# A change to a kernel

A Trainium2 kernel in raw Bass. Each change is traced through the code before it is run; then its result is given, and at the end why.

## The inputs

From the reference program:

~~~python
kernel_name = 'mk_lm_tower_d1_tok_ids768_r4_43e9fb'
~~~

The reference program's inputs, by name, type and shape:

~~~text
x: int32 [64, 128]
L0_tok_weight: float32 [50257, 192]
L0_attn_gate1: float32 []
L0_attn_in_proj_w: float32 [1030, 192]
L0_attn_conv_w: float32 [640, 4]
L0_attn_conv_b: float32 [640]
L0_attn_dt_bias: float32 [6]
L0_attn_A_log: float32 [6]
L0_attn_D: float32 [6]
L0_attn_norm_w: float32 [384]
L0_attn_out_proj_w: float32 [192, 384]
L0_ffn_Wsc: float32 [192, 4]
L0_ffn_bsc: float32 [4]
L0_ffn_W1c: float32 [4, 192, 768]
L0_ffn_b1c: float32 [4, 768]
L0_ffn_W2c: float32 [4, 768, 192]
L0_ffn_b2c: float32 [4, 192]
L0_ffn_Wsu: float32 [192, 4]
L0_ffn_bsu: float32 [4]
L0_ffn_W1u: float32 [4, 192, 768]
L0_ffn_b1u: float32 [4, 768]
L0_ffn_W2u: float32 [4, 768, 192]
L0_ffn_b2u: float32 [4, 192]
~~~

## The kernel

This version passes the check below. Parts that the changes do not touch are left out, as marked.

~~~python
from contextlib import ExitStack
import concourse.bass as bass
# ... lines 3 to 8 stand in the diff
ds = bass.ds
P = 128
SEQS, L = 64, 128
NT = SEQS * L
D = 192
DB = D - P
GS = 4
NG = SEQS // GS
# ... lines 17 to 22 left out
F = 768
FC = F // P
FH = F // 2
NE = 4
CAP = NT // NE
LIST = NT
# ... lines 29 to 36 stand in the diff
CREDIT = 1
MAGIC = 12582912.0
QMAX, QEPS, LNEPS = 127.0, 1e-8, 1e-5
NO_SLOT = 40000.0
STEPS = dict(quant=4, clip=4, tap=10, dt0=1, soft=12, ssd=4, h1=2, pick1=2, pick2=11, find=6)
def wait(eng, sem, value):
    if not (isinstance(value, int) and value <= 0):
        eng.wait_ge(sem, value)
def wait_apart(eng, sem, value, marks):
    if not (isinstance(value, int) and value <= 0):
        eng.wait_ge(sem, value)
        if not isinstance(value, int):
            eng.sem_inc(marks, 1)
class Chain:
    def __init__(self, eng, sem, turn, steps):
        self.eng, self.sem, self.base, self.steps, self.n = eng, sem, turn * steps, steps, 0
    def __call__(self, ins, marks=None):
        self.n += 1
        ins.then_inc(self.sem, 1)
        if marks is None:
            self.eng.wait_ge(self.sem, self.base + self.n)
        else:
            wait_apart(self.eng, self.sem, self.base + self.n, marks)
# ... lines 60 to 74 left out
def build(nc, A, out):
    with ExitStack() as ctx:
        def sb(name, shape, dt=F32, c=ctx):
            return c.enter_context(nc.sbuf_tensor(name, shape, dt))
        def sem(name):
            return ctx.enter_context(nc.semaphore(name))
# ... lines 81 to 83 left out
        list_c = nc.dram_tensor("list_c", [NLIST, 1], I32, kind="Internal").ap()
        list_u = nc.dram_tensor("list_u", [NLIST, 1], I32, kind="Internal").ap()
        out_rows = out.rearrange("b l c -> (b l) c")
        ident = sb("ident", [P, P])
        ones = sb("ones", [P, P])
        le = sb("le", [P, P])
        lt = sb("lt", [P, P])
# ... lines 91 to 95 left out
        xids = sb("xids", [P, SEQS + GS], I32)
        w4 = sb("w4", [P, NE])
        conf = sb("conf", [P, SEQS])
        ohc = sb("ohc", [P, SEQS, NE])
# ... lines 100 to 115 stand in the diff
        cw, cb = sb("cw", [P, XT, TAPS], c=a), sb("cb", [P, XT], c=a)
        wo = sb("wo", [P, ZT, D], c=a)
        nw, dskip = sb("nw", [P, ZT], c=a), sb("dskip", [P, ZT], c=a)
        dtb, nega = sb("dtb", [P, HEADS], c=a), sb("nega", [P, HEADS], c=a)
# ... lines 120 to 148 left out
        oh = sb("oh", [P, GS, 2, NE], c=a)
        m8, e8, s8 = (sb(n, [P, GS, 2], c=a) for n in ("m8", "e8", "s8"))
        dst = sb("dst", [P, GS, NE], c=a)
        dest = sb("dest", [P, GS], c=a)
# ... lines 153 to 161 stand in the diff
        zero = sb("zero", [P, SEQS])
        drop = sb("drop", [P, SEQS])
        slotf = sb("slotf", [P, SEQS])
        slot4, tok4 = sb("slot4", [P, 2, GS], I32), sb("tok4", [P, 2, GS], I32)
# ... lines 166 to 177 stand in the diff
        s_idx = sem("gather_index")
        s_gath = [sem(f"gathered{p}") for p in range(2)]
        s_ve, s_rstd, s_xn, s_hx = sem("var1"), sem("rstd1_s"), sem("xn_s"), sem("hx_s")
        s_tr1, s_xt = sem("transposed1"), sem("xt_s")
        s_mm, s_ci, s_cv, s_xbc, s_z = sem("projected"), sem("conv_started"), sem("conv_done"), sem("xbc_s"), sem("z_s")
        s_zc = sem("z_copied")
        s_nm2, s_nr2 = sem("mean_times_rstd"), sem("shift2_s")
        s_dtp, s_dab, s_u, s_dt = sem("dt_projected"), sem("dt_abs"), sem("dt_exp"), sem("dt_s")
        s_sl, s_sg, s_e, s_cx, s_xd, s_m, s_yp, s_yd, s_y2 = (sem(n) for n in (
            "seg_left", "seg_sums", "decays", "cb_and_x", "xd_s", "mixed", "y_product", "y_read", "y_gated"))
        s_sq, s_sqa, s_ssq, s_ms, s_rs, s_o, s_h1, s_ve2, s_rstd2, s_xn2 = (sem(n) for n in (
            "y_squared", "y_squares_added", "y_sums", "mean_square", "rms", "out_product", "h1_s", "var2", "rstd2_s", "xn2_s"))
        s_tr2, s_x2t, s_rt, s_d, s_el, s_oh, s_pf, s_dest = (sem(n) for n in (
            "transposed2", "x2t_s", "routers", "logits", "router_exp", "one_hot", "prefixes", "dest_s"))
        s_st = [sem(f"stored{p}") for p in range(2)]
        s_sc = [sem(f"listed{p}") for p in range(2)]
        c_pool, c_sqa = sem("pool_chain"), sem("chain_squares")
        ch = {n: sem(f"chain_{n}") for n in STEPS}
        s_cmp, s_cnt, s_tab, s_slot = sem("compared"), sem("counted"), sem("tiles_listed"), sem("slots_found")
        s_s4 = sem("slot_copied")
# ... lines 198 to 236 stand in the diff
            eng.dma_start(b2_[:, :], b2).then_inc(done, 16)
        def experts_sp(sp, m):
            sp.wait_ge(s_tab, m + 1)
            if m == 0:
                sp.wait_ge(s_fill, 48)
                for p in range(2):
                    sp.wait_ge(s_sc[p], 64 * (NG // 2))
# ... lines 244 to 254 stand in the diff
            for dst_, src in (
                (xids[:, 0:SEQS], A["x_t"]), (win_a[:, :], A["w_in"][0:P, :]), (win_b[:, :], A["w_in"][P:D, :]),
                (cw[:, :, :], A["conv_w"].rearrange("(m p) k -> p m k", p=P)),
                (cb[:, :], A["conv_b"]),
# ... lines 259 to 263 left out
            ):
                sp.dma_start(dst_, src).then_inc(s_wa, 16)
            sp.wait_ge(s_const, 1)
# ... lines 267 to 273 stand in the diff
                    sp.wait_ge(s_xn2, g + 1)
                    sp.dma_start(hr_by_seq[:, ds(GS * g, GS), :], hr[:, (u + 1) % 2, :, :]).then_inc(s_st[(u + 1) % 2], 16)
            pipeline(sp, body)
# ... lines 277 to 279 left out
        def _(pool):
            chain = [0]
            def link(ins):
                chain[0] += 1
                ins.then_inc(c_pool, 1)
                pool.wait_ge(c_pool, chain[0])
# ... lines 286 to 298 left out
            for s_ in (s_oh, s_el, s_dest, s_scd, *s_st):
                pool.sem_inc(s_, CREDIT)
# ... lines 301 to 303 left out
            def gather(g, u):
                p = u % 2
                wait_apart(pool, s_ve, g - 1, marks_pool)
                nc.gpsimd.tensor_copy(gidx[:, p, :], xids[:, ds(GS * g, GS)]).then_inc(s_idx, 1)
                wait_apart(pool, s_idx, g + 1, marks_pool)
                for j in range(GS):
                    nc.gpsimd.indirect_dma_start(
                        out=gath[:, p, j, :], out_offset=None, in_=A["table"][:, :],
                        in_offset=bass.IndirectOffsetOnAxis(ap=gidx[:, p, j:j + 1], axis=0)).then_inc(s_gath[p], 16)
            def body(i, u):
                g1, g2, g3, g4, g5 = stages(i, u)
                def seg_left(g, p, j):
                    wait_apart(pool, s_dt, g + 1, marks_pool)
                    wait_apart(pool, s_sg, GS * g + j - 1, marks_pool)
# ... lines 318 to 320 left out
                def gate_y(j):
# ... lines 322 to 324 left out
                    if j == 0:
                        wait_apart(pool, s_z, g3 + 1, marks_pool)
                        wait_apart(pool, s_zc, ZT * (g3 + 1), marks_pool)
                    wait_apart(pool, s_yd, GS * g3 + j + 1, marks_pool)
# ... lines 329 to 337 left out
                if g4 is not None:
                    wait_apart(pool, s_ms, g4 + 1, marks_pool)
# ... lines 340 to 342 left out
                if g1 is not None:
                    wait_apart(pool, s_ve, g1 + 1, marks_pool)
                    nc.gpsimd.tensor_tensor(rstd1[:, u % 2, :], ve1[:, u % 2, :], neghalf[:, :], ALU.pow).then_inc(s_rstd, 1)
                    wait_apart(pool, s_rstd, g1 + 1, marks_pool)
                    wait_apart(pool, s_tr1, 2 * g1, marks_pool)
# ... lines 348 to 354 left out
                if g1 is not None:
                    wait_apart(pool, s_xn, g1 + 1, marks_pool)
                    wait_apart(pool, s_h1, 2 * (g1 - 3), marks_pool)
# ... lines 358 to 361 left out
                if g4 is not None:
                    wait_apart(pool, s_ve2, g4 + 1, marks_pool)
                    nc.gpsimd.tensor_tensor(rstd2[:, :], ve2[:, :], neghalf[:, :], ALU.pow).then_inc(s_rstd2, 1)
                    wait_apart(pool, s_rstd2, g4 + 1, marks_pool)
                    nc.gpsimd.tensor_tensor(nm2[:, :], mv2[:, :, 0], rstd2[:, :], ALU.mult).then_inc(s_nm2, 1)
                    wait_apart(pool, s_nm2, g4 + 1, marks_pool)
# ... lines 368 to 371 left out
                if g5 is not None:
                    p = u % 2
                    wait_apart(pool, s_dest, CREDIT + g5 + 1, marks_pool)
                    for j in range(GS):
                        nc.gpsimd.indirect_dma_start(
                            out=list_c[:, :], out_offset=bass.IndirectOffsetOnAxis(ap=desti[:, p, j:j + 1], axis=0),
                            in_=toki[:, p, j:j + 1], in_offset=None).then_inc(s_sc[p], 16)
                if g5 is not None:
                    wait_apart(pool, s_sc[u % 2], 64 * (earlier(i, u, 4) + 1), marks_pool)
                    pool.sem_inc(s_scd, 1)
            gather(0, 0)
            wait_apart(pool, s_fill, 48, marks_pool)
            pipeline(pool, body)
            def list_dropped(i, p):
                wait_apart(pool, s_su[p], 64 * i, marks_pool)
                g = 2 * i + p
                nc.gpsimd.tensor_copy(slot4[:, p, :], slot_u[:, ds(GS * g, GS)])
                nc.gpsimd.tensor_copy(tok4[:, p, :], tok[:, ds(GS * g, GS)]).then_inc(s_s4, 1)
                wait_apart(pool, s_s4, g + 1, marks_pool)
                for j in range(GS):
                    nc.gpsimd.indirect_dma_start(
                        out=list_u[:, :], out_offset=bass.IndirectOffsetOnAxis(ap=slot4[:, p, j:j + 1], axis=0),
                        in_=tok4[:, p, j:j + 1], in_offset=None,
# ... lines 395 to 441 stand in the diff
        def _(act):
            act.wait_ge(s_wa, n_wa)
            nc.scalar.activation(nega[:, :], nega[:, :], ACT.Exp).then_inc(s_pe_, 1)
            nc.scalar.activation(gate[:, :], gate[:, :], ACT.Exp, scale=-1.0).then_inc(s_sig, 1)
            def body(i, u):
# ... lines 447 to 455 left out
                def start(m):
# ... lines 457 to 465 left out
                    elif m == XT:
                        nc.scalar.copy(zs[:, p, m - XT, :], mm[m % 2][:, :]).then_inc(s_zc, 1)
                    else:
                        nc.scalar.activation(zs[:, p, m - XT, :], mm[m % 2][:, :], ACT.Silu).then_inc(s_zc, 1)
# ... lines 470 to 477 left out
                def from_tp(g, k, half):
                    rows = (P, DB)[half]
                    if g is None:
                        return
                    if k == 2:
                        act.wait_ge(s_tr2, 2 * g + half + 1)
                        wait(act, s_rt, g)
                        nc.scalar.copy((x2t_a, x2t_b)[half][:, :], tp[0:rows, :]).then_inc(s_x2t, 1)
                    else:
                        act.wait_ge(s_tr1, 2 * g + half + 1)
                        wait(act, s_mm, (XT + ZT) * (g - 1))
                        nc.scalar.copy((xt_a, xt_b)[half][:, u % 2, :], tp[0:rows, :]).then_inc(s_xt, 1)
# ... lines 490 to 518 left out
                if g4 is not None:
                    p = (u + 1) % 2
                    act.wait_ge(s_nr2, g4 + 1)
                    for j in range(GS):
                        last = nc.scalar.activation(hr[:, p, j, D:2 * D], hr[:, p, j, 0:D], ACT.Identity,
                                                    bias=nm2[:, j:j + 1], scale=rstd2[:, j:j + 1])
# ... lines 525 to 545 stand in the diff
            mmul = nc.tensor.matmul
            pe.wait_ge(s_const, 1)
            pe.wait_ge(s_wa, n_wa)
            pe.wait_ge(s_prep, 1)
            def body(i, u):
# ... lines 551 to 622 left out
                def out_product(q):
                    if g4 is None:
                        return
                    wait(pe, s_h1, 2 * g4 + q)
                    if q == 0:
                        pe.wait_ge(s_ms, g4 + 1)
                        wait(pe, s_d, g4)
                    for j in range(2):
                        for c in range(ZT):
                            last = mmul(misc[:, OUTC + j * D:OUTC + (j + 1) * D],
                                        ybuf[:, (u + 1) % 2, c, (2 * q + j) * L:(2 * q + j + 1) * L],
                                        wo[:, c, :], start=(c == 0), stop=(c == ZT - 1))
                    last.then_inc(s_o, 1)
                def to_tp(g, k, half):
                    if g is None:
                        return
                    rows, c0 = (P, DB)[half], half * P
# ... lines 640 to 647 left out
                    else:
                        wait_apart(pe, (s_xt, s_x2t)[k - 1], 2 * g + 1, marks_pe)
# ... lines 650 to 667 left out
                def prefixes():
# ... lines 669 to 674 left out
                    mmul(misc[:, PFC:PFC + GS * NE], ones[:, :], acc[:, 0:GS, :], start=False, stop=True).then_inc(s_pf, 1)
# ... lines 676 to 702 left out
                to_tp(g1, 1, 1)
                prefixes()
                y(3)
# ... lines 706 to 782 stand in the diff
            v = nc.vector
            ts, tt, stt = v.tensor_scalar, v.tensor_tensor, v.scalar_tensor_tensor
            n_setup = [0]
            def link(ins):
                n_setup[0] += 1
                ins.then_inc(c_setup, 1)
                dve.wait_ge(c_setup, n_setup[0])
# ... lines 790 to 794 left out
            ts(nega[:, :], nega[:, :], -1.0, None, ALU.mult).then_inc(s_prep, 1)
# ... lines 796 to 817 left out
            def body(i, u):
# ... lines 819 to 965 left out
                def places():
# ... lines 967 to 977 left out
                    v.tensor_copy(toki[:, p, :], tok[:, ds(GS * g5, GS)]).then_inc(s_dest, 1)
# ... lines 979 to 1008 left out
            def link(ins):
                nf[0] += 1
                ins.then_inc(c_find, 1)
                dve.wait_ge(c_find, nf[0])
            dve.wait_ge(s_dest, CREDIT + NG)
# ... lines 1014 to 1049 stand in the diff
            link(v.memset(thr[:, :], 0.0))
            by_e = lambda t_: t_[:, :, :].rearrange("p b e -> p e b")
            confb = conf[:, :].unsqueeze(1).broadcast_to([P, NE, SEQS])
# ... lines 1053 to 1062 stand in the diff
                link(v.tensor_reduce(tot[:, :], counts, AX.X, ALU.add))
                link(ts(tot[:, :], tot[:, :], float(CAP), None, ALU.is_ge))
                link(tt(tot[:, :], tot[:, :], step[:, :], ALU.mult))
                link(tt(thr[:, :], thr[:, :], tot[:, :], ALU.add))
# ... lines 1067 to 1088 stand in the diff
                link(ts(tmp[:, :, :], tmp[:, :, :], -1.0, 1.0, ALU.mult, ALU.add))
                link(tt(tmp[:, :, :], tmp[:, :, :], by_e(ohc), ALU.mult))
                link(v.tensor_reduce(drop[:, :], tmp[:, :, :].rearrange("p e b -> p b e"), AX.X, ALU.add))
                link(tt(cmp_[:, :, :], by_e(ohu), drop[:, :].unsqueeze(1).broadcast_to([P, NE, SEQS]), ALU.mult))
                for e in range(NE):
# ... lines 1094 to 1140 stand in the diff
    import numpy as np
    import concourse.bacc as bacc
# ... lines 1143 to 1148 stand in the diff
        "d_skip": np.repeat(np.asarray(L0_attn_D), HD).reshape(ZT, P).T, "norm_w": np.asarray(L0_attn_norm_w).reshape(ZT, P).T,
        "gate": rows(L0_attn_gate1), "w_out": np.asarray(L0_attn_out_proj_w).T,
# ... lines 1151 to 1162 stand in the diff
    for name in _INS:
        arrays[f"in_{name}_dram"] = np.ascontiguousarray(a[name])
        args[name] = nc.dram_tensor(f"in_{name}_dram", arrays[f"in_{name}_dram"].shape,
                                    mybir.dt.from_np(arrays[f"in_{name}_dram"].dtype), kind="ExternalInput").ap()
# ... lines 1167 to 1170 left out
~~~

## The check

Each version is built for the chip and then run in the instruction-level simulator with its race detector on. The run must end, and the outputs must be finite and agree with the reference within bounds. A version can fail by a data race, a semaphore race, a deadlock, NaN or inf, wrong values, a read of memory that it has not written, or a refusal by the build. The simulator fills memory that was never written with NaN and refuses most reads of bytes that still belong to an earlier tile.

## Change 1, to the kernel above

~~~diff
--- before.py
+++ after.py
@@ -3,6 +3,7 @@
 from concourse import mybir
 F32 = mybir.dt.float32
 I32 = mybir.dt.int32
+BF16 = mybir.dt.bfloat16
 ALU = mybir.AluOpType
 ACT = mybir.ActivationFunctionType
 AX = mybir.AxisListType
@@ -29,8 +30,9 @@
 NLIST = NE * LIST + P
 DUMMY = NT
 UT = 4
-CT = (NT // P + NE - 1 + UT - 1) // UT * UT
-DT_ = ((NT - CAP) // P + NE - 1 + UT - 1) // UT * UT
+TL = UT * P
+TT = (NT // TL + NE, (NT - CAP) // TL + NE)
+TS = NT // TL
 BITS = 28
 SEARCH = BITS // UT
 LISTING = SEARCH + 2
@@ -100,16 +102,16 @@
         ohu = sb("ohu", [P, SEQS, NE])
         acc = sb("acc", [P, GS + 1, NE])
         w1a = sb("w1a", [P, NE * F])
-        w1b = sb("w1b", [DB + 1, NE * F])
+        w1b = sb("w1b", [P, NE * FH])
         w2s = sb("w2s", [P, NE * FC * D])
-        b2s = sb("b2s", [1, NE * D])
-        tile_c = sb("tile_c", [1, 2, CT], I32)
-        tile_u = sb("tile_u", [1, 2, DT_], I32)
-        turns_u = sb("turns_u", [1, 1], I32)
+        b1s, b2s = sb("b1s", [P, NE * FC]), sb("b2s", [P, NE * D])
+        turn_of = [sb(f"turn_of{m}", [1, 2, TT[m]], I32) for m in range(2)]
+        turns_e = [sb(f"turns_e{m}", [1, 2, NE], I32) for m in range(2)]
+        turns_n = [sb(f"turns_n{m}", [1, 1], I32) for m in range(2)]
         lst = sb("lst", [1, 4, NE])
-        trow = sb("trow", [1, 4, CT])
+        trow = sb("trow", [1, 4, TT[0]])
         slot_u = sb("slot_u", [P, SEQS], I32)
-        iota = sb("iota", [1, CT])
+        iota = sb("iota", [1, TT[0]])
         base_e = sb("base_e", [1, NE])
         a = ctx.enter_context(ExitStack())
         win_a, win_b = sb("win_a", [P, PROJ], c=a), sb("win_b", [DB, PROJ], c=a)
@@ -153,9 +155,9 @@
         desti, toki = sb("desti", [P, 2, GS], I32, c=a), sb("toki", [P, 2, GS], I32, c=a)
         a.close()
         w1a_u = sb("w1a_u", [P, NE * F])
-        w1b_u = sb("w1b_u", [DB + 1, NE * F])
+        w1b_u = sb("w1b_u", [P, NE * FH])
         w2s_u = sb("w2s_u", [P, NE * FC * D])
-        b2s_u = sb("b2s_u", [1, NE * D])
+        b1s_u, b2s_u = sb("b1s_u", [P, NE * FC]), sb("b2s_u", [P, NE * D])
         key, cmp_, eqk = sb("key", [P, NE, SEQS]), sb("cmp_", [P, NE, SEQS]), sb("eqk", [P, NE, SEQS])
         scn, tmp = sb("scn", [P, NE, SEQS]), sb("tmp", [P, NE, SEQS])
         thr, cand, tot, step, need = (sb(n, [P, NE]) for n in ("thr", "cand", "tot", "step", "need"))
@@ -166,12 +168,14 @@
         ids = sb("ids", [P, UT, 1], I32)
         xg = sb("xg", [P, UT, 2 * D])
         og = sb("og", [P, UT, D])
-        fx_a, fx_b = sb("fx_a", [P, 2, P]), sb("fx_b", [DB + 1, 2, P])
-        hg = sb("hg", [P, 2, F])
+        fx_a, fx_b = sb("fx_a", [P, 2, P]), sb("fx_b", [P, 2, P])
+        NC = NE * SEQS + NE
+        cnt_a, cnt_b, ones_b, lt_b = (sb(n, [P, w], BF16) for n, w in (("cnt_a", NC), ("cnt_b", NC), ("ones_b", P), ("lt_b", P)))
         ht = sb("ht", [P, 2, F])
         osb = sb("osb", [P, UT, D])
         tp, mm0, mm1, sg0, sg1, cx, yb, misc = (bank(n) for n in ("tp", "mm0", "mm1", "sg0", "sg1", "cx", "yb", "misc"))
         mm = [mm0, mm1]
+        hid, outp = ((mm0, mm1), (sg0, sg1)), (cx, yb)
         DTC, SQC, RTC, PFC, OUTC = 0, 32, 64, 96, 128
         s_wa, s_wc, s_wu, s_fill = sem("weights_a"), sem("weights_c"), sem("weights_u"), sem("lists_filled")
         s_const, s_prep, s_pe_, s_sig = sem("constants"), sem("prepared"), sem("exp_a_log"), sem("exp_gate")
@@ -198,39 +202,37 @@
         s_scd = sem("listed")
         s_su = [sem(f"listed_u{p}") for p in range(2)]
         s_dts, s_free, s_keys = sem("dt_values"), sem("stage_a_done"), sem("search_begun")
-        marks_dve, marks_pe, marks_pool = sem("marks_dve"), sem("marks_pe"), sem("marks_pool")
+        marks_dve, marks_pe, marks_pool, marks_act, marks_sp = (
+            sem(f"marks_{n}") for n in ("dve", "pe", "pool", "act", "sp"))
         c_setup, c_find = sem("chain_setup"), sem("chain_lists")
         block = ctx.enter_context(nc.Block())
         hr_by_seq = hr_dram[0:NT, :].rearrange("(b l) c -> l b c", l=L)
         n_wa = 16 * 17
-        fm2 = sem("tile_out_product")
-        f_id = [sem(f"tile_ids{u}") for u in range(UT)]
-        f_g = [sem(f"tile_gathered{u}") for u in range(UT)]
-        f_s = [sem(f"tile_scattered{u}") for u in range(UT)]
-        f_t, f_x, f_m1, f_ge, f_h, f_ht, f_o = (sem(n) for n in (
-            "tile_transposed", "tile_x", "tile_hidden_product", "tile_gelu", "tile_hidden_transposed", "tile_hidden", "tile_out"))
-        TURNS = [CT // UT, DT_ // UT]
-        T0 = [0, CT]
-        I0 = [0, CT // UT]
+        n_w = 16 * (5 + NE)
+        def of_both(name):
+            return [sem(f"{name}{m}") for m in range(2)]
+        f_t, f_x, f_m1, f_ge, f_m2, f_r, f_o = (of_both(n) for n in (
+            "tile_transposed", "tile_x", "tile_hidden_product", "tile_gelu", "tile_out_product", "tile_rest", "tile_out"))
+        f_id, f_g, f_s = ([[sem(f"{n}{m}_{u}") for u in range(UT)] for m in range(2)]
+                          for n in ("tile_ids", "tile_gathered", "tile_scattered"))
+        s_first = sem("first_mixture_done")
         def turn(i, body):
             for u in range(UT):
                 body(i, u, i * UT + u)
-        def turns(eng, m, body):
-            turn(0, body)
-            if m == 0:
-                with eng.Fori(1, TURNS[0]) as i:
-                    turn(i, body)
-                return TURNS[0]
-            n = eng.value_load(turns_u[0:1, 0:1], min_val=1, max_val=TURNS[1])
-            with eng.Fori(1, TURNS[1]) as i:
+        def turns(eng, m, body, start=1):
+            n = 1 + eng.value_load(turns_n[m][0:1, 0:1], min_val=0, max_val=TT[m] - 1)
+            with eng.Fori(start, TT[m]) as i:
                 with eng.If(i < n):
                     turn(i, body)
             return n
         def load_experts(eng, to, names, done):
-            w1a_, w1b_, w2_, b2_ = to
-            w1, w2, b2 = (A[n] for n in names)
+            w1a_, w1b_, w2_, b1_, b2_ = to
+            w1, w2, b1, b2 = (A[n] for n in names)
             eng.dma_start(w1a_[:, :].rearrange("p (e f) -> p e f", e=NE), w1[:, 0:P, :].rearrange("e p f -> p e f")).then_inc(done, 16)
-            eng.dma_start(w1b_[:, :].rearrange("p (e f) -> p e f", e=NE), w1[:, P:D + 1, :].rearrange("e p f -> p e f")).then_inc(done, 16)
+            for n in range(2):
+                eng.dma_start(w1b_[n * DB:(n + 1) * DB, :].rearrange("p (e f) -> p e f", e=NE),
+                              w1[:, P:D, n * FH:(n + 1) * FH].rearrange("e p f -> p e f")).then_inc(done, 16)
+            eng.dma_start(b1_[:, :], b1).then_inc(done, 16)
             for e in range(NE):
                 eng.dma_start(w2_[:, e * FC * D:(e + 1) * FC * D].rearrange("p (c n) -> p c n", c=FC),
                              w2[e].rearrange("(c p) n -> p c n", p=P)).then_inc(done, 16)
@@ -244,11 +246,13 @@
             else:
                 for p in range(2):
                     sp.wait_ge(s_su[p], 64 * (NG // 2))
-            lists, table, n = ((list_c, tile_c, CT), (list_u, tile_u, DT_))[m]
+                sp.wait_ge(s_first, 1)
+            lists = (list_c, list_u)[m]
             def body(i, u, t):
-                wait(sp, f_s[u], 16 * (I0[m] + i))
-                row = sp.value_load(table[0:1, 0, ds(t, 1)], min_val=0, max_val=NLIST - P)
-                sp.dma_start(ids[:, u, :], lists[ds(row, P), :]).then_inc(f_id[u], 16)
+                row = sp.value_load(turn_of[m][0:1, 0, ds(i, 1)], min_val=0, max_val=NLIST - TL)
+                wait_apart(sp, f_s[m][u], 16 * i, marks_sp)
+                sp.dma_start(ids[:, u, :], lists[ds(row + u * P, P), :]).then_inc(f_id[m][u], 16)
+            turn(0, body)
             turns(sp, m, body)
         @block.sync
         def _(sp):
@@ -267,7 +271,7 @@
             for lst_ in (list_c, list_u):
                 sp.dma_start(lst_.rearrange("(p n) o -> p (n o)", p=P), fill[:, :]).then_inc(s_fill, 16)
             sp.dma_start(hr_dram[NT:NT + P, :], zrow[:, :]).then_inc(s_fill, 16)
-            load_experts(sp, (w1a, w1b, w2s, b2s), ("w1c", "w2c", "b2c"), s_wc)
+            load_experts(sp, (w1a, w1b, w2s, b1s, b2s), ("w1c", "w2c", "b1c", "b2c"), s_wc)
             def body(i, u):
                 g = stages(i, u)[3]
                 if g is not None:
@@ -395,47 +399,51 @@
                         bounds_check=NE * LIST - 1, oob_is_err=False).then_inc(s_su[p], 16)
             def experts(m):
                 def gather_tile(i, u, t):
-                    wait_apart(pool, f_id[u], 16 * (I0[m] + i + 1), marks_pool)
+                    wait_apart(pool, f_id[m][u], 16 * (i + 1), marks_pool)
                     nc.gpsimd.indirect_dma_start(
                         out=xg[:, u, :], out_offset=None, in_=hr_dram[:, :],
-                        in_offset=bass.IndirectOffsetOnAxis(ap=ids[:, u, :], axis=0)).then_inc(f_g[u], 16)
+                        in_offset=bass.IndirectOffsetOnAxis(ap=ids[:, u, :], axis=0)).then_inc(f_g[m][u], 16)
                     if m == 1:
                         nc.gpsimd.indirect_dma_start(
                             out=og[:, u, :], out_offset=None, in_=out_rows,
                             in_offset=bass.IndirectOffsetOnAxis(ap=ids[:, u, :], axis=0),
-                            bounds_check=NT - 1, oob_is_err=False).then_inc(f_g[u], 16)
+                            bounds_check=NT - 1, oob_is_err=False).then_inc(f_g[m][u], 16)
                 def scatter_tile(u, t):
-                    wait_apart(pool, f_o, T0[m] + t + 1, marks_pool)
+                    wait_apart(pool, f_o[m], t + 1, marks_pool)
                     nc.gpsimd.indirect_dma_start(
                         out=out_rows, out_offset=bass.IndirectOffsetOnAxis(ap=ids[:, u, :], axis=0),
-                        in_=osb[:, u, :], in_offset=None, bounds_check=NT - 1, oob_is_err=False).then_inc(f_s[u], 16)
+                        in_=osb[:, u, :], in_offset=None, bounds_check=NT - 1, oob_is_err=False).then_inc(f_s[m][u], 16)
                 def body(i, u, t):
                     gather_tile(i, u, t)
                     if not (isinstance(t, int) and t < 2):
                         scatter_tile((u - 2) % UT, t - 2)
+                def listing_turn(i):
+                    for u in range(UT):
+                        body(i, u, i * UT + u)
+                        if u % 2:
+                            list_dropped(i - LISTING, u // 2)
+                turn(0, body)
                 if m == 0:
-                    turn(0, body)
                     with pool.Fori(1, LISTING) as i:
                         turn(i, body)
-                    def listing_turn(i):
-                        for u in range(UT):
-                            body(i, u, i * UT + u)
-                            if u % 2:
-                                list_dropped(i - LISTING, u // 2)
                     wait_apart(pool, s_slot, 1, marks_pool)
                     listing_turn(LISTING)
-                    with pool.Fori(LISTING + 1, TURNS[0]) as i:
+                    with pool.Fori(LISTING + 1, TS) as i:
                         listing_turn(i)
-                    n = TURNS[0]
+                    n = turns(pool, m, body, TS)
+                    for g in range(TS - LISTING, NG // 2):
+                        for p in range(2):
+                            list_dropped(g, p)
                 else:
-                    n = turns(pool, 1, body)
+                    n = turns(pool, m, body)
                 for u in (UT - 2, UT - 1):
                     scatter_tile(u, (n - 1) * UT + u)
                 for u in range(UT):
-                    wait_apart(pool, f_s[u], 16 * (I0[m] + n), marks_pool)
+                    wait_apart(pool, f_s[m][u], 16 * n, marks_pool)
             for p in range(2):
                 wait_apart(pool, s_st[p], CREDIT + 16 * (NG // 2), marks_pool)
             experts(0)
+            pool.sem_inc(s_first, 1)
             pool.wait_ge(s_tab, 2)
             experts(1)
         @block.scalar
@@ -525,21 +533,43 @@
                     last.then_inc(s_xn2, 1)
             pipeline(act, body)
             def experts(m):
-                def body(i, u, t):
-                    T = T0[m] + t
-                    act.wait_ge(f_t, T + 1)
-                    wait(act, f_m1, 2 * (T - 1))
+                b1_ = (b1s, b1s_u)[m]
+                def copy_x(T, u):
+                    act.wait_ge(f_t[m], T + 1)
+                    wait(act, f_m1[m], 3 * (T - 1))
                     nc.scalar.copy(fx_a[:, u % 2, :], tp[:, 0:P])
-                    nc.scalar.copy(fx_b[0:DB, u % 2, :], tp[0:DB, P:2 * P]).then_inc(f_x, 1)
-                    wait(act, f_h, 2 * (T - 1))
-                    for n, b in enumerate((mm0, mm1)):
-                        act.wait_ge(f_m1, 2 * T + n + 1)
-                        nc.scalar.activation(hg[:, u % 2, n * FH:(n + 1) * FH], b[:, 0:FH], ACT.Gelu).then_inc(f_ge, 1)
-                turns(act, m, body)
+                    for n in range(2):
+                        last = nc.scalar.copy(fx_b[n * DB:(n + 1) * DB, u % 2, :], tp[0:DB, P:2 * P])
+                    last.then_inc(f_x[m], 1)
+                def gelus(T, u, e):
+                    wait(act, f_m2[m], T - 1)
+                    for c in range(3):
+                        wait_apart(act, f_m1[m], 3 * T + c + 1, marks_act)
+                        for n in range(2):
+                            k = 3 * n + c
+                            last = nc.scalar.activation(ht[:, u % 2, k * P:(k + 1) * P], hid[u % 2][n][:, c * P:(c + 1) * P],
+                                                        ACT.Gelu, bias=b1_[:, ds(e * FC + k, 1)])
+                    last.then_inc(f_ge[m], 1)
+                def whole_turn(i):
+                    e = act.value_load(turn_of[m][0:1, 1, ds(i, 1)], min_val=0, max_val=NE - 1)
+                    copy_x(UT * i, 0)
+                    for u in range(UT):
+                        if u < UT - 1:
+                            copy_x(UT * i + u + 1, u + 1)
+                        gelus(UT * i + u, u, e)
+                whole_turn(0)
+                n = 1 + act.value_load(turns_n[m][0:1, 0:1], min_val=0, max_val=TT[m] - 1)
+                with act.Fori(1, TT[m]) as i:
+                    with act.If(i < n):
+                        whole_turn(i)
             act.wait_ge(s_free, 1)
-            load_experts(act, (w1a_u, w1b_u, w2s_u, b2s_u), ("w1u", "w2u", "b2u"), s_wu)
+            load_experts(act, (w1a_u, w1b_u, w2s_u, b1s_u, b2s_u), ("w1u", "w2u", "b1u", "b2u"), s_wu)
+            act.wait_ge(s_tab, 1)
+            act.wait_ge(s_wc, n_w)
             experts(0)
+            act.wait_ge(s_wu, n_w)
             act.wait_ge(s_tab, 2)
+            act.wait_ge(s_first, 1)
             experts(1)
         @block.tensor
         def _(pe):
@@ -706,77 +736,63 @@
             pipeline(pe, body)
             pe.wait_ge(s_cmp, 1)
             mmul(yb[:, 0:NE], ones[:, :], acc[:, 0, :], start=True, stop=True).then_inc(s_cnt, 1)
-            def count(pairs, k):
-                pe.wait_ge(s_cmp, k)
-                for n, (l_, r_) in enumerate(pairs):
-                    last = mmul(misc[:, 0:NE * SEQS], l_, r_, start=(n == 0), stop=(n == len(pairs) - 1))
-                last.then_inc(s_cnt, 1)
             def experts(m):
-                table = (tile_c, tile_u)[m]
-                w1a_, w1b_, w2_, b2_ = ((w1a, w1b, w2s, b2s), (w1a_u, w1b_u, w2s_u, b2s_u))[m]
-                def hidden_transposed(T, u):
-                    for n in range(2):
-                        pe.wait_ge(f_ge, 2 * T + n + 1)
-                        wait(pe, f_ht, 2 * (T - 1) + n + 1)
-                        for c in range(3):
-                            last = nc.tensor.transpose((sg0, sg1)[n][:, c * P:(c + 1) * P],
-                                                       hg[:, u % 2, (3 * n + c) * P:(3 * n + c + 1) * P], ident[:, :])
-                        last.then_inc(f_h, 1)
-                def out_product(t, u):
-                    T = T0[m] + t
-                    e = pe.value_load(table[0:1, 1, ds(t, 1)], min_val=0, max_val=NE - 1)
-                    pe.wait_ge(f_ht, 2 * T + 2)
-                    wait(pe, f_o, T)
-                    for c in range(FC):
-                        mmul(cx[:, 0:D], ht[:, u % 2, c * P:(c + 1) * P], w2_[:, ds(e * (FC * D) + c * D, D)],
-                             start=(c == 0), stop=False)
-                    mmul(cx[:, 0:D], ones[0:1, :], b2_[:, ds(e * D, D)], start=False, stop=True).then_inc(fm2, 1)
-                def body(i, u, t):
-                    T = T0[m] + t
-                    first = isinstance(t, int) and t == 0
-                    pe.wait_ge(f_g[u], (16 * (i + 1)) if m == 0 else 16 * I0[1] + 32 * (i + 1))
-                    wait(pe, f_x, T)
+                w1a_, w1b_, w2_ = ((w1a, w1b, w2s), (w1a_u, w1b_u, w2s_u))[m]
+                def transpose_x(i, u, T):
+                    pe.wait_ge(f_g[m][u], 16 * (m + 1) * (i + 1))
+                    wait(pe, f_x[m], T)
                     nc.tensor.transpose(tp[:, 0:P], xg[:, u, D:D + P], ident[:, :])
-                    nc.tensor.transpose(tp[0:DB, P:2 * P], xg[:, u, D + P:2 * D], ident[:, :]).then_inc(f_t, 1)
-                    if not first:
-                        hidden_transposed(T - 1, u - 1)
-                    e = pe.value_load(table[0:1, 1, ds(t, 1)], min_val=0, max_val=NE - 1)
-                    pe.wait_ge(f_x, T + 1)
-                    for n in range(2):
-                        wait(pe, f_ge, 2 * (T - 1) + n + 1)
-                        mmul(mm[n][:, 0:FH], fx_a[:, u % 2, :], w1a_[:, ds(e * F + n * FH, FH)], start=True, stop=False)
-                        mmul(mm[n][:, 0:FH], fx_b[:, u % 2, :], w1b_[:, ds(e * F + n * FH, FH)],
-                             start=False, stop=True).then_inc(f_m1, 1)
-                    if not first:
-                        out_product(t - 1, u - 1)
-                def search(i, u, t):
-                    body(i, u, t)
-                    count([(ones[:, :], cmp_[:, :, :])], t + 2)
-                def ranks(i, u, t):
-                    body(i, u, t)
-                    if u:
-                        count([[(ones[:, :], cmp_[:, :, :])],
-                               [(lt[:, :], eqk[:, :, :]), (ones[:, :], scn[:, :, :])],
-                               [(lt[:, :], cmp_[:, :, :]), (ones[:, :], scn[:, :, :])]][u - 1], BITS + 2 + u)
-                    if u == UT - 1:
-                        mmul(yb[:, 0:NE], ones[:, :], tot[:, :], start=True, stop=True).then_inc(s_cnt, 1)
-                if m == 0:
-                    turn(0, search)
-                    with pe.Fori(1, SEARCH) as i:
-                        turn(i, search)
-                    turn(SEARCH, ranks)
-                    with pe.Fori(SEARCH + 1, TURNS[0]) as i:
-                        turn(i, body)
-                    n = TURNS[0]
-                else:
-                    n = turns(pe, 1, body)
-                hidden_transposed(T0[m] + n * UT - 1, UT - 1)
-                out_product(n * UT - 1, UT - 1)
-            pe.wait_ge(s_wc, 16 * 7)
+                    nc.tensor.transpose(tp[0:DB, P:2 * P], xg[:, u, D + P:2 * D], ident[:, :]).then_inc(f_t[m], 1)
+                def hidden_product(T, u, e):
+                    pe.wait_ge(f_x[m], T + 1)
+                    wait(pe, f_ge[m], T - 1)
+                    for c in range(3):
+                        for n in range(2):
+                            mmul(hid[u % 2][n][:, c * P:(c + 1) * P], w1a_[:, e * F + (3 * n + c) * P:e * F + (3 * n + c + 1) * P],
+                                 fx_a[:, u % 2, :], start=True, stop=False)
+                        for n in range(2):
+                            r = slice(n * DB, (n + 1) * DB)
+                            last = mmul(hid[u % 2][n][:, c * P:(c + 1) * P], w1b_[r, e * FH + c * P:e * FH + (c + 1) * P],
+                                        fx_b[r, u % 2, :], start=False, stop=True)
+                        last.then_inc(f_m1[m], 1)
+                def out_product(T, u, e):
+                    pe.wait_ge(f_ge[m], T + 1)
+                    wait(pe, f_o[m], T - 1)
+                    for k in range(FC):
+                        last = mmul(outp[u % 2][:, 0:D], ht[:, u % 2, k * P:(k + 1) * P],
+                                    w2_[:, (e * FC + k) * D:(e * FC + k + 1) * D], start=(k == 0), stop=(k == FC - 1))
+                    last.then_inc(f_m2[m], 1)
+                def count(T):
+                    pe.wait_ge(s_cmp, T + 2)
+                    mmul(misc[:, 0:NC], ones_b[:, :], cnt_a[:, :], start=True, stop=False)
+                    mmul(misc[:, 0:NC], lt_b[:, :], cnt_b[:, :], start=False, stop=True).then_inc(s_cnt, 1)
+                def whole_turn(i, e):
+                    T = UT * i
+                    transpose_x(i, 0, T)
+                    for u in range(UT):
+                        if u < UT - 1:
+                            transpose_x(i, u + 1, T + u + 1)
+                        hidden_product(T + u, u, e)
+                        if u:
+                            out_product(T + u - 1, u - 1, e)
+                            if m == 0:
+                                count(T + u - 1)
+                    out_product(T + UT - 1, UT - 1, e)
+                    if m == 0:
+                        count(T + UT - 1)
+                whole_turn(0, 0)
+                for e in range(NE):
+                    n = pe.value_load(turns_e[m][0:1, 0, e:e + 1], min_val=0, max_val=TT[m])
+                    first = 0 if e == 0 else 1 + pe.value_load(turns_e[m][0:1, 1, e:e + 1], min_val=0, max_val=TT[m])
+                    with pe.Fori(1 if e == 0 else 0, NT // TL if m == 0 else TT[1] - NE) as i:
+                        with pe.If(i < n):
+                            whole_turn(i + first, e)
+            pe.wait_ge(s_wc, n_w)
             pe.wait_ge(s_keys, 1)
             experts(0)
             pe.wait_ge(s_tab, 2)
-            pe.wait_ge(s_wu, 16 * 7)
+            pe.wait_ge(s_wu, n_w)
+            pe.wait_ge(s_first, 1)
             experts(1)
         @block.vector
         def _(dve):
@@ -1014,36 +1030,39 @@
             dve.sem_inc(s_cmp, 1)
             link(v.tensor_copy(trow[:, 0, :], iota[:, :]))
             dve.wait_ge(s_cnt, 1)
-            def tile_table(table, n, counts):
+            def turn_table(m, counts):
                 link(tt(lst[:, 0, :], counts, base_e[:, :], ALU.subtract))
-                link(ts(lst[:, 1, :], lst[:, 0, :], float(P - 1), 1.0 / P, ALU.add, ALU.mult))
-                link(ts(lst[:, 1, :], lst[:, 1, :], 0.5 - 0.5 / P, MAGIC, ALU.subtract, ALU.add))
+                link(ts(lst[:, 1, :], lst[:, 0, :], float(TL - 1), 1.0 / TL, ALU.add, ALU.mult))
+                link(ts(lst[:, 1, :], lst[:, 1, :], 0.5 - 0.5 / TL, MAGIC, ALU.subtract, ALU.add))
                 link(ts(lst[:, 1, :], lst[:, 1, :], MAGIC, None, ALU.subtract))
+                link(ts(lst[:, 1, 0:1], lst[:, 1, 0:1], 1.0, None, ALU.max))
                 link(v.tensor_copy(lst[:, 2, 0:1], lst[:, 1, 0:1]))
                 for e in range(1, NE):
                     link(tt(lst[:, 2, e:e + 1], lst[:, 2, e - 1:e], lst[:, 1, e:e + 1], ALU.add))
-                link(ts(lst[:, 3, :], lst[:, 1, :], -float(P), float(LIST), ALU.mult, ALU.add))
-                r = trow[:, :, 0:n]
-                link(ts(r[:, 1, :], r[:, 0, :], float(P), None, ALU.mult))
+                link(ts(lst[:, 3, :], lst[:, 1, :], -float(TL), float(LIST), ALU.mult, ALU.add))
+                r = trow[:, :, 0:TT[m]]
+                link(ts(r[:, 1, :], r[:, 0, :], float(TL), None, ALU.mult))
                 link(v.memset(r[:, 2, :], 0.0))
                 for e in range(NE - 1):
                     link(ts(r[:, 3, :], r[:, 0, :], lst[:, 2, e:e + 1], None, ALU.is_ge))
-                    link(tt(r[:, 2, :], r[:, 2, :], r[:, 3, :], ALU.add))
+                    tt(r[:, 2, :], r[:, 2, :], r[:, 3, :], ALU.add)
                     link(stt(out=r[:, 1, :], in0=r[:, 3, :], scalar=lst[:, 3, e:e + 1], in1=r[:, 1, :],
                              op0=ALU.mult, op1=ALU.add))
-                link(ts(lst[:, 3, 0:1], lst[:, 2, NE - 1:NE], 0.5 * (UT - 1), 1.0 / UT, ALU.add, ALU.mult))
-                link(ts(lst[:, 3, 0:1], lst[:, 3, 0:1], MAGIC, MAGIC, ALU.add, ALU.subtract))
-                link(ts(lst[:, 3, 0:1], lst[:, 3, 0:1], 1.0, None, ALU.max))
-                v.tensor_copy(turns_u[:, :], lst[:, 3, 0:1])
-                v.tensor_copy(table[:, 0, :], r[:, 1, :])
-                v.tensor_copy(table[:, 1, :], r[:, 2, :]).then_inc(s_tab, 1)
-            tile_table(tile_c, CT, yb[0:1, 0:NE])
+                v.tensor_copy(turn_of[m][:, 0, :], r[:, 1, :])
+                v.tensor_copy(turn_of[m][:, 1, :], r[:, 2, :])
+                v.tensor_copy(turns_e[m][:, 0, :], lst[:, 1, :])
+                stt(out=turns_e[m][:, 1, :], in0=lst[:, 2, :], scalar=-1.0, in1=lst[:, 1, :], op0=ALU.add, op1=ALU.subtract)
+                ts(turns_n[m][:, :], lst[:, 2, NE - 1:NE], -1.0, None, ALU.add).then_inc(s_tab, 1)
+            turn_table(0, yb[0:1, 0:NE])
             for p in range(2):
                 dve.wait_ge(s_st[p], CREDIT + 16 * (NG // 2))
                 dve.wait_ge(s_sc[p], 64 * (NG // 2))
             dve.wait_ge(s_gath[0], 64 * (NG // 2 + 1))
             dve.sem_inc(s_free, 1)
-            v.memset(fx_b[DB:DB + 1, :, :], 1.0)
+            v.memset(cnt_a[:, :], 0.0)
+            v.memset(cnt_b[:, :], 0.0)
+            v.memset(ones_b[:, :], 1.0)
+            v.tensor_copy(lt_b[:, :], lt[:, :])
             v.memset(zero[:, :], 0.0)
             v.memset(og[:, :, :], 0.0)
             link(v.memset(step[:, :], 1.0))
@@ -1053,10 +1072,11 @@
             eb = lambda t_: t_[:, :].unsqueeze(2).broadcast_to([P, NE, SEQS])
             link(tt(key[:, :, :], by_e(ohc), confb, ALU.mult))
             link(stt(out=key[:, :, :], in0=by_e(ohc), scalar=1.0, in1=key[:, :, :], op0=ALU.subtract, op1=ALU.add))
+            cnt = lambda t_: t_[:, 0:NE * SEQS].rearrange("p (e b) -> p e b", e=NE)
+            counts = cnt(misc)
             link(tt(cand[:, :], thr[:, :], step[:, :], ALU.add))
-            tt(cmp_[:, :, :], key[:, :, :], eb(cand), ALU.is_ge).then_inc(s_cmp, 1)
+            tt(cnt(cnt_a), key[:, :, :], eb(cand), ALU.is_ge).then_inc(s_cmp, 1)
             dve.sem_inc(s_keys, 1)
-            counts = misc[:, 0:NE * SEQS].rearrange("p (e b) -> p e b", e=NE)
             def search(t):
                 link = Chain(dve, ch["find"], t, STEPS["find"])
                 dve.wait_ge(s_cnt, t + 2)
@@ -1067,22 +1087,24 @@
                 link(ts(step[:, :], step[:, :], 0.5, None, ALU.mult))
                 link(tt(cand[:, :], thr[:, :], step[:, :], ALU.add))
                 link.end()
-                tt(cmp_[:, :, :], key[:, :, :], eb(cand), ALU.is_ge).then_inc(s_cmp, 1)
+                tt(cnt(cnt_a), key[:, :, :], eb(cand), ALU.is_ge).then_inc(s_cmp, 1)
             def above():
-                dve.wait_ge(s_cmp, BITS + 2)
-                tt(cmp_[:, :, :], key[:, :, :], eb(thr), ALU.is_gt).then_inc(s_cmp, 1)
+                dve.wait_ge(s_cnt, BITS + 2)
+                tt(cmp_[:, :, :], key[:, :, :], eb(thr), ALU.is_gt)
                 link(tt(eqk[:, :, :], key[:, :, :], eb(thr), ALU.is_equal))
+                v.tensor_copy(cnt(cnt_a), cmp_[:, :, :]).then_inc(s_cmp, 1)
             def at_threshold():
-                dve.wait_ge(s_cnt, BITS + 2)
+                dve.wait_ge(s_cnt, BITS + 3)
                 link(v.tensor_reduce(tot[:, :], counts, AX.X, ALU.add))
                 link(ts(need[:, :], tot[:, :], -1.0, float(CAP), ALU.mult, ALU.add))
                 for e in range(NE):
                     last = v.tensor_tensor_scan(out=scn[:, e, :], data0=eqk[:, e, :], data1=zero[:, :], initial=0.0,
                                                 op0=ALU.add, op1=ALU.add)
                 link(last)
-                tt(scn[:, :, :], scn[:, :, :], eqk[:, :, :], ALU.subtract).then_inc(s_cmp, 1)
+                v.tensor_copy(cnt(cnt_b), eqk[:, :, :])
+                tt(cnt(cnt_a), scn[:, :, :], eqk[:, :, :], ALU.subtract).then_inc(s_cmp, 1)
             def dropped():
-                dve.wait_ge(s_cnt, BITS + 3)
+                dve.wait_ge(s_cnt, BITS + 4)
                 link(tt(tmp[:, :, :], counts, eb(need), ALU.is_lt))
                 link(tt(tmp[:, :, :], tmp[:, :, :], eqk[:, :, :], ALU.mult))
                 link(tt(tmp[:, :, :], tmp[:, :, :], cmp_[:, :, :], ALU.add))
@@ -1094,47 +1116,54 @@
                     last = v.tensor_tensor_scan(out=scn[:, e, :], data0=cmp_[:, e, :], data1=zero[:, :],
                                                 initial=float(e * LIST // P), op0=ALU.add, op1=ALU.add)
                 link(last)
-                link(v.tensor_copy(tot[:, :], scn[:, :, SEQS - 1]))
-                tt(scn[:, :, :], scn[:, :, :], cmp_[:, :, :], ALU.subtract).then_inc(s_cmp, 1)
+                v.tensor_copy(cnt_a[:, NE * SEQS:NC], scn[:, :, SEQS - 1])
+                v.tensor_copy(cnt(cnt_b), cmp_[:, :, :])
+                tt(cnt(cnt_a), scn[:, :, :], cmp_[:, :, :], ALU.subtract).then_inc(s_cmp, 1)
             def slots():
-                dve.wait_ge(s_cnt, BITS + 4)
+                dve.wait_ge(s_cnt, BITS + 5)
                 link(tt(tmp[:, :, :], counts, cmp_[:, :, :], ALU.mult))
                 link(v.tensor_reduce(slotf[:, :], tmp[:, :, :].rearrange("p e b -> p b e"), AX.X, ALU.add))
                 link(ts(drop[:, :], drop[:, :], -NO_SLOT, NO_SLOT, ALU.mult, ALU.add))
                 link(tt(slotf[:, :], slotf[:, :], drop[:, :], ALU.add))
                 v.tensor_copy(slot_u[:, :], slotf[:, :]).then_inc(s_slot, 1)
-                dve.wait_ge(s_cnt, BITS + 5)
-                tile_table(tile_u, DT_, yb[0:1, 0:NE])
+                turn_table(1, misc[0:1, NE * SEQS:NC])
+                dve.sem_inc(s_cmp, 1)
             def experts(m):
-                def body(i, u, t, between=None):
-                    T = T0[m] + t
-                    wait(dve, fm2, T - 1)
-                    for n, b in enumerate((sg0, sg1)):
-                        dve.wait_ge(f_h, 2 * T + n + 1)
-                        v.tensor_copy(ht[:, u % 2, n * FH:(n + 1) * FH], b[:, 0:FH]).then_inc(f_ht, 1)
-                    if between is not None:
-                        between()
-                    dve.wait_ge(fm2, T + 1)
+                b2_ = (b2s, b2s_u)[m]
+                def body(i, u, t):
                     rest = xg[:, u, 0:D] if m == 0 else og[:, u, :]
-                    tt(osb[:, u, :], cx[:, 0:D], rest, ALU.add).then_inc(f_o, 1)
+                    e = dve.value_load(turn_of[m][0:1, 1, ds(i, 1)], min_val=0, max_val=NE - 1)
+                    dve.wait_ge(f_g[m][u], 16 * (m + 1) * (i + 1))
+                    tt(osb[:, u, :], rest, b2_[:, ds(e * D, D)], ALU.add).then_inc(f_r[m], 1)
+                    dve.wait_ge(f_r[m], t + 1)
+                    dve.wait_ge(f_m2[m], t + 1)
+                    tt(osb[:, u, :], outp[u % 2][:, 0:D], osb[:, u, :], ALU.add).then_inc(f_o[m], 1)
                 def searching(i, u, t):
-                    body(i, u, t, lambda: search(t))
+                    body(i, u, t)
+                    search(t)
                 def ranking(i, u, t):
-                    body(i, u, t, (above, at_threshold, dropped, slots)[u])
+                    body(i, u, t)
+                    (above, at_threshold, dropped, slots)[u]()
+                def passing(i, u, t):
+                    body(i, u, t)
+                    dve.sem_inc(s_cmp, 1)
                 if m == 0:
                     turn(0, searching)
                     with dve.Fori(1, SEARCH) as i:
                         turn(i, searching)
                     turn(SEARCH, ranking)
-                    with dve.Fori(SEARCH + 1, TURNS[0]) as i:
-                        turn(i, body)
+                    turns(dve, m, passing, SEARCH + 1)
                 else:
-                    dve.wait_ge(s_tab, 2)
-                    turns(dve, 1, body)
+                    turn(0, body)
+                    turns(dve, m, body)
+            dve.wait_ge(s_wc, n_w)
             experts(0)
+            dve.wait_ge(s_tab, 2)
+            dve.wait_ge(s_wu, n_w)
+            dve.wait_ge(s_first, 1)
             experts(1)
 _INS = ["x_t", "table", "w_in", "conv_w", "conv_b", "dt_bias", "a_log", "d_skip", "norm_w", "gate", "w_out",
-        "w_route", "b_route", "w4", "iota", "base_e", "w1c", "w2c", "b2c", "w1u", "w2u", "b2u"]
+        "w_route", "b_route", "w4", "iota", "base_e", "w1c", "w2c", "b1c", "b2c", "w1u", "w2u", "b1u", "b2u"]
 def kernel(x, L0_tok_weight, L0_attn_gate1, L0_attn_in_proj_w, L0_attn_conv_w, L0_attn_conv_b, L0_attn_dt_bias,
            L0_attn_A_log, L0_attn_D, L0_attn_norm_w, L0_attn_out_proj_w, L0_ffn_Wsc, L0_ffn_bsc, L0_ffn_W1c, L0_ffn_b1c,
            L0_ffn_W2c, L0_ffn_b2c, L0_ffn_Wsu, L0_ffn_bsu, L0_ffn_W1u, L0_ffn_b1u, L0_ffn_W2u, L0_ffn_b2u):
@@ -1143,6 +1172,8 @@
     from concourse.bass_utils import run_bass_kernel_spmd as run
     def rows(v):
         return np.broadcast_to(np.asarray(v).reshape(1, -1), (P, np.asarray(v).size))
+    def by_part(b):
+        return np.asarray(b).reshape(NE * FC, P).T
     a = {
         "x_t": np.asarray(x).T, "table": L0_tok_weight, "w_in": np.asarray(L0_attn_in_proj_w).T, "conv_w": L0_attn_conv_w,
         "conv_b": np.asarray(L0_attn_conv_b).reshape(XT, P).T, "dt_bias": rows(L0_attn_dt_bias), "a_log": rows(L0_attn_A_log),
@@ -1151,12 +1182,10 @@
         "w_route": np.concatenate([L0_ffn_Wsc, L0_ffn_Wsu], axis=1),
         "b_route": rows(np.concatenate([L0_ffn_bsc, L0_ffn_bsu])),
         "w4": np.broadcast_to(np.arange(NE, 0, -1, dtype=np.float32), (P, NE)),
-        "iota": np.arange(CT, dtype=np.float32).reshape(1, CT),
+        "iota": np.arange(TT[0], dtype=np.float32).reshape(1, TT[0]),
         "base_e": (np.arange(NE) * LIST).astype(np.float32).reshape(1, NE),
-        "w1c": np.concatenate([L0_ffn_W1c, np.asarray(L0_ffn_b1c)[:, None, :]], axis=1), "w2c": L0_ffn_W2c,
-        "b2c": np.asarray(L0_ffn_b2c).reshape(1, -1),
-        "w1u": np.concatenate([L0_ffn_W1u, np.asarray(L0_ffn_b1u)[:, None, :]], axis=1), "w2u": L0_ffn_W2u,
-        "b2u": np.asarray(L0_ffn_b2u).reshape(1, -1),
+        "w1c": L0_ffn_W1c, "w2c": L0_ffn_W2c, "b1c": by_part(L0_ffn_b1c), "b2c": rows(L0_ffn_b2c),
+        "w1u": L0_ffn_W1u, "w2u": L0_ffn_W2u, "b1u": by_part(L0_ffn_b1u), "b2u": rows(L0_ffn_b2u),
     }
     nc = bacc.Bacc("TRN2", target_bir_lowering=False, num_devices=1)
     arrays, args = {}, {}
~~~

### Trace

1. Hunks in order, no judgement.
- Names: `BF16`, `TL = 512`, `TT = (20, 16)`, `TS = 16`.
- Buffers: `w1b` becomes 128 rows of half width, `b1s`/`b2s` are per partition, `turn_of`, `turns_e` and `turns_n` replace the tile tables; `fx_b` has 128 rows, `hg` goes, bf16 `cnt_a`, `cnt_b`, `ones_b`, `lt_b` come.
- Banks: `hid = ((mm0, mm1), (sg0, sg1))`, `outp = (cx, yb)`.
- Semaphores: `f_*` per mixture, `s_first`, new marks.
- SP, Pool: ids by turn, the remainder of `list_dropped` after the loop.
- ACT: copies of x and Gelu straight into `ht`. PE: per-expert loops, three chunks per hidden product, count in bf16. DVE: turn table, ranks, bias and rest added ahead.
- Host: biases transposed and replicated.

2. Weights and space. `load_experts` issues w1a, two w1b halves, b1, four w2 and b2: nine DMAs, 144 = `n_w = 16 * (5 + NE)`. `w1b` shrinks from 12288 to 6144 bytes per partition in both copies and `hg` (6144) goes, so the additions (`cnt_a`/`cnt_b` 520 each, `b1s` 96) are covered. Closed.

3. Turn table. Is `first` right? For counts of 3, 5, 4, 4 turns, `lst[1]` = 3,5,4,4 and `lst[2]` = 3,8,12,16. `turns_e[1]` = lst2 - 1 - lst1 = -1,2,7,11, and PE loads only e >= 1 and adds 1, giving 3,8,12. Row of turn 3 is 3*512 + 8192 - 1536 = 8192, the start of list 1. An empty expert 0 gets one turn by the `max` line. The largest start is 24576 + 15*512 = 32256, under 32896 - 512. `turns_n` is 15 here, n = 16. The unlinked `tt` into `r[:, 2, :]` is followed by a linked `stt` in the same FIFO engine. Closed.

4. Turns agree? SP, ACT: 0, then 1..n-1. DVE: 0..6 searching, 7 ranking, `turns` from 8. Pool: 0, 1..8, 9, 10..15, then `turns` from 16; n is at least 16 because 8192/512 = 16. `list_dropped` covers 0..6 in the loops and 7 afterwards, eight in all, = `NG // 2`. Closed.

5. Search handshake. `s_cmp` is 1, then 2 by the first compare. `count(0)` waits 2 and sets `s_cnt` 2; `search(0)` waits 2 and sets `s_cmp` 3. `search(27)` leaves 30; `count(28)` gives `s_cnt` 30, for which `above` waits (`BITS + 2`). Then 31, 32, 33 pair `at_threshold`, `dropped`, `slots`. `slots` raises `s_cmp` to 34 only after `turn_table(1, ...)`, which protects `misc`; `count(32)` waits 34, and `passing` adds one per tile. Does bf16 lose values? `scn` reaches at most 192 + 64 = 256, exact in bf16; sums go into fp32 PSUM. `cnt_b`'s tail of four stays zero by memset. Closed.

6. Deadlock over the tile pipeline? PE: transpose 0, transpose 1 (f_x 1), hidden 0, transpose 2 (f_x 2), hidden 1, out 0 (f_ge 1), count 0. ACT: copies 0 and 1, gelus 0, copy 2 (f_t 3, f_m1 3), gelus 1 (f_m1 up to 6). Each wait is met by something earlier on the other queue. Pool gathers t before it waits `f_o` for t - 2, and PE reaches out(t-2) having needed only gather t. No cycle.

7. Reuse of buffers. `fx_a[u % 2]`: copy T waits f_m1 3(T-1), which is the end of hidden T-2. `ht`: gelus T waits f_m2 T-1, end of out T-2. `outp[u % 2]`: out T waits f_o T-1, DVE's read of tile T-2. `hid[u % 2]`: hidden T waits `f_ge` T-1, gelus of T-2. `osb` is rewritten after `f_g`, which follows `f_id`, which follows `f_s`. `s_first` separates the mixtures after all `f_s`. Closed between tiles.

8. Row tiles. The second part of the product uses rows 0:64 into `hid[..][0]` and rows 64:128 into `hid[..][1]`. The Trainium skill (PSUM) forbids two different row tiles in one bank at once; here the banks differ, and the operands agree in partitions because both are sliced with the same `r`. The next K=128 matmul uses all rows. `start=True` at chunk c+1 clears bits in the bank after chunk c's group has ended, leaving its data. Closed.

9. Within one tile: who touches a `hid` bank at the same time? PE's loop is
`for c in range(3): ... hid[u % 2][n][:, c * P:(c + 1) * P] ... last.then_inc(f_m1[m], 1)`
with waits only before it: `f_x` and `f_ge` T-1. Nothing is waited for between chunks. ACT does `wait_apart(act, f_m1[m], 3 * T + c + 1, marks_act)` and then reads `hid[u % 2][n][:, c * P:(c + 1) * P]`.
By numbers, T = 0: PE ends chunk 0, `f_m1` = 1. ACT is released and reads mm0 columns 0:128, then mm1 columns 0:128. PE, with no wait, writes mm0 columns 128:256 and mm1 columns 128:256 for chunk 1. A slot is 128*4 = 512 bytes, so chunks 0, 1 and 2 lie at 0, 512 and 1024 of one 2 KiB bank. The columns are disjoint, but bank and all four quadrants are the same.

10. Does something order them? ACT's read of chunk 0 and PE's write of chunk 1 are both successors of the `f_m1` increment, and the first ACT signal, `f_ge`, comes after chunk 2's Gelus. So no edge exists in either direction. The Trainium skill's PSUM page says that a TensorE write and a ScalarE read in one bank and quadrant at once raise `PSUM_COLLISION`, disjoint columns included, and that guards go by bank, not address. The removed code signalled `f_m1` once per bank, after the bank's last matmul, so PE's next write went to the other bank. The window is real: an ACTIVATE of 128 columns lasts hundreds of ns, while PE's chunk 1 follows at once.

11. Remaining places. ACT copies `tp[0:64]` into partitions 64:128 of `fx_b`: both starts are quadrant starts. DVE reads `cx` while PE writes `yb`, different banks. `misc` and `tp` are guarded per bank by `s_cmp` and `f_x`. DVE's `rest` plus `b2_` have the same start partition. `og` is set to zero before any gather. No further fault.

12. Weighing. The tables, counts and handshakes come out right, and no deadlock or bad operand was found. The fault met first is on the very first tile of mixture 0: PE writing chunk 1 of mm0/mm1 while ACT reads chunk 0 of the same banks, with no order between them. It recurs on every tile. The remaining doubt is whether the detector judges disjoint columns of one bank. The forecast is a data race in the form of a PSUM bank conflict.

Verdict before the run: it fails with a data race (chance of passing: 33 in 100).

### Result

The version failed with a data race.

~~~text
PsumBankConflict: PSUM bank conflict (core 0): Activation READ(mm0) and the earlier PE WRITE(mm0) both use PSUM bank 1, partitions 0-31, and nothing orders them: the earlier instruction is PE instruction #1838 and engine Activation is only synchronized with PE instructions through #1833.
Prior Instruction I-4777 :  PE Matmult out=[dt.float32@mm0_set+256:[[512, 128], [1, 128]]] in=[dt.float32@fx_a_set:[[256, 128], [1, 128]], dt.float32@w1a_set+256:[[3072, 128], [1, 128]]] start_tensor_calc=True stop_tensor_calc=False tile_size=(128, 128) tile_position=(0, 0) 
Current Instruction I-2608 : ACT Activation out=[dt.float32@ht_set:[[1536, 128], [1, 128]]] in=[dt.float32@mm0_set:[[512, 128], [1, 128]], dt.float32@b1s_set:R[Activation_tmp_2606][[24, 128], [1, 1]], 1, 0] func=ActivationFunctionType.Gelu 
~~~

## Trying a fix

Steps 9 and 10 found this fault. Activation I-2608 is tile 0's chunk 0 Gelu on mm0. PE I-4777, PE instruction #1838, writes mm0+256, chunk 2. Activation is synchronized only through #1833, chunk 0's last matmul. Its Gelus must wait for all three chunks.

~~~diff
--- before.py
+++ after.py
@@ -544,6 +544,6 @@
                 def gelus(T, u, e):
                     wait(act, f_m2[m], T - 1)
+                    wait_apart(act, f_m1[m], 3 * T + 3, marks_act)
                     for c in range(3):
-                        wait_apart(act, f_m1[m], 3 * T + c + 1, marks_act)
                         for n in range(2):
                             k = 3 * n + c
~~~

Gelus of tile T now start after its last hidden matmul, and PE returns to that bank pair only after `f_ge` T + 1. PE never needs tile T's Gelus to finish hidden T, so no deadlock arises. `f_m1` still counts three per tile, as `copy_x` expects, and no space is added. The remaining risk is a second fault, hidden so far, in the row tiles, the ranking handshake or the turns of the second mixture. Chance of passing: 79 in 100.

The patched version passed the check.

The run confirms that no fault is left that this check reports; the patched version was not run on a chip. The patch cures the fault. Beyond the per-bank guard it adds little order: since `f_m1` is raised after a matmul into the second bank of the pair, the first bank's Gelus also wait for that bank's last matmul. It gives up the overlap of chunk 0's and chunk 1's Gelus with the later matmuls of the same tile. `f_m1` could instead be signalled once per tile, after the chunk loop, with both waits rescaled.

## Why change 1 failed

The rule is on the Trainium skill's PSUM page: a TensorE write and a ScalarE read in one bank and quadrant at once raise `PSUM_COLLISION`, disjoint columns included, and the read mostly returns wrong data. Before the change, Gelu n waited `2 * T + n + 1`, the end of its bank's matmuls, and PE waited `f_ge` before writing that bank again. A chip would be harmed whenever the two overlap; not run.

The trace in hindsight. Steps 9 and 10 decided it: no wait between chunks, and the guard goes by bank. Step 9 follows chunk 0's read against chunk 1's write; the message names chunk 2's write, which is equally unordered, so the cause is the same.

Recounted, these hold: nine DMAs give 144 in step 2, `turns_e` plus PE's 1 gives 3, 8, 12 in step 3, and the chunks start at 0, 512 and 1024 bytes in step 9.

The result settles step 12's doubt: the detector does judge disjoint columns of one bank. The patched version keeps the rest of the change and passes, so the handshakes, ranks and row tiles of steps 3 to 8 met no objection in the simulator. Its one moved wait leaves the counts of `f_m1` that step 6 uses as they were, and no second fault was named.

To carry over. When a change signals a consumer on another engine part-way through filling a PSUM bank, check that each later write of the producer goes to another bank or another 32-partition quadrant, or waits for the read, or that the read waits for it; disjoint columns do not separate them.
